# Self-attention phase: where the next batch's value projections join the queue of pending matmul jobs

A Trainium2 kernel in Tile, reviewed for correctness before it was run.

## The reference

~~~python
import numpy as np
import jax
import jax.numpy as jnp
def _softmax(x, axis=-1):
    return jax.nn.softmax(x, axis=axis)
def _gelu(x):
    return jax.nn.gelu(x, approximate=True)
def _silu(x):
    return jax.nn.silu(x)
def _sigmoid(x):
    return jax.nn.sigmoid(x)
def _layernorm(x, axis=-1, eps=1e-05):
    m = jnp.mean(x, axis=axis, keepdims=True)
    v = jnp.var(x, axis=axis, keepdims=True)
    return (x - m) / jnp.sqrt(v + eps)
def _scatter_add(tgt, idx, src, axis=0):
    return tgt.at[idx].add(src)
def _segment_sum(src, seg, n):
    return jax.ops.segment_sum(src, seg, n)
kernel_name = 'mk_decoder_preln_d1_seqx_r4_23ee3c'
def setup_inputs(seed: int=0):
    np.random.seed(seed)
    _w = jnp.asarray
    def _rec_inputs():
        import jax
        import jax.numpy as jnp
        _rk = jax.random.key(seed)
        x = 7.22e-05 + 1 * jax.random.normal(jax.random.fold_in(_rk, 1), (4, 512, 512), jnp.float32)
        _lenS = 512 - jax.random.randint(jax.random.fold_in(_rk, 7), (4,), 0, max(1, 512 // 4) + 1, jnp.int32)
        _lenS2 = 512 - jax.random.randint(jax.random.fold_in(_rk, 8), (4,), 0, max(1, 512 // 4) + 1, jnp.int32)
        _ctx_512P = jax.random.normal(jax.random.fold_in(_rk, 11), (4, 16, 128), jnp.float32)
        _ctx_512c = jax.random.dirichlet(jax.random.fold_in(_rk, 511), 0.3 * jnp.ones((16,), jnp.float32), (4, 512))
        _ctx_512t = jnp.einsum('bsk,bkd->bsd', _ctx_512c, _ctx_512P)
        _ctx_512t = _ctx_512t * jax.lax.rsqrt(jnp.mean(jnp.square(_ctx_512t)) + 1e-12) * 0.953939
        ctx_512 = -0.000514642 + 1.00011 * (_ctx_512t + 0.3 * jax.random.normal(jax.random.fold_in(_rk, 611), (4, 512, 128), jnp.float32))
        return (x, ctx_512)
    x, ctx_512 = _rec_inputs()
    def _L0_attn_setup():
        import jax, jax.numpy as jnp
        import numpy as np
        B, S, HID = (1, 1024, 512)
        NH, NKV, D = (16, 4, 128)
        QPG = NH // NKV
        GROUP = (QPG + 2) * D
        TOTAL = NKV * GROUP
        key = jax.random.key(seed)
        k0, k1, k2 = jax.random.split(key, 3)
        x = jax.random.normal(k0, (B, S, HID), dtype=jnp.float32)
        weight_qkv = jax.random.normal(k1, (TOTAL, HID), dtype=jnp.float32) * 0.02
        weight_proj = jax.random.normal(k2, (HID, NH * D), dtype=jnp.float32) * 0.02
        return {'x': x, 'weight_qkv': weight_qkv, 'weight_proj': weight_proj}
    _L0_attn_all = _L0_attn_setup()
    _L0_attn_in = {k: v for k, v in _L0_attn_all.items() if k in ('weight_qkv', 'weight_proj')}
    del _L0_attn_all
    def _L0_xattn_setup():
        import jax, jax.numpy as jnp
        import numpy as np
        import math
        NUM_Q_HEADS = 32
        NUM_KV_HEADS = 8
        key = jax.random.key(seed)
        k1, k2, k3 = jax.random.split(key, 3)
        B, S, E = (2, 512, 512)
        kv_E = NUM_KV_HEADS * (E // NUM_Q_HEADS)
        q = jax.random.normal(k1, (B, S, E), dtype=jnp.float32)
        k = jax.random.normal(k2, (B, S, kv_E), dtype=jnp.float32)
        v = jax.random.normal(k3, (B, S, kv_E), dtype=jnp.float32)
        return {'q': q, 'k': k, 'v': v}
    _L0_xattn_all = _L0_xattn_setup()
    _L0_xattn_in = {k: v for k, v in _L0_xattn_all.items() if k in ()}
    del _L0_xattn_all
    def _L0_ffn_setup():
        import jax, jax.numpy as jnp
        import numpy as np
        E = 8
        K = 2
        C = 512
        I = 352
        IS = I * 2
        B, T = (2, 512)
        key = jax.random.key(seed)
        ks = jax.random.split(key, 9)
        s = 0.02
        return {'x': jax.random.normal(ks[0], (B, T, C), dtype=jnp.float32), 'gate_w': jax.random.normal(ks[1], (E, C), dtype=jnp.float32) * s, 'w1': jax.random.normal(ks[2], (E, I, C), dtype=jnp.float32) * s, 'w2': jax.random.normal(ks[3], (E, I, C), dtype=jnp.float32) * s, 'w3': jax.random.normal(ks[4], (E, C, I), dtype=jnp.float32) * s, 'sw1': jax.random.normal(ks[5], (IS, C), dtype=jnp.float32) * s, 'sw2': jax.random.normal(ks[6], (IS, C), dtype=jnp.float32) * s, 'sw3': jax.random.normal(ks[7], (C, IS), dtype=jnp.float32) * s}
    _L0_ffn_all = _L0_ffn_setup()
    _L0_ffn_in = {k: v for k, v in _L0_ffn_all.items() if k in ('gate_w', 'w1', 'w2', 'w3', 'sw1', 'sw2', 'sw3')}
    del _L0_ffn_all
    return {'x': x, 'ctx_512': ctx_512, 'L0_attn_weight_qkv': _L0_attn_in['weight_qkv'], 'L0_attn_weight_proj': _L0_attn_in['weight_proj'], 'L0_ffn_gate_w': _L0_ffn_in['gate_w'], 'L0_ffn_w1': _L0_ffn_in['w1'], 'L0_ffn_w2': _L0_ffn_in['w2'], 'L0_ffn_w3': _L0_ffn_in['w3'], 'L0_ffn_sw1': _L0_ffn_in['sw1'], 'L0_ffn_sw2': _L0_ffn_in['sw2'], 'L0_ffn_sw3': _L0_ffn_in['sw3']}
def reference(x, ctx_512, L0_attn_weight_qkv, L0_attn_weight_proj, L0_ffn_gate_w, L0_ffn_w1, L0_ffn_w2, L0_ffn_w3, L0_ffn_sw1, L0_ffn_sw2, L0_ffn_sw3):
    import jax
    import jax.numpy as jnp
    def _L0_attn_ref(x, weight_qkv, weight_proj):
        import jax, jax.numpy as jnp
        import numpy as np
        B, S, HID = (1, 1024, 512)
        NH, NKV, D = (16, 4, 128)
        QPG = NH // NKV
        GROUP = (QPG + 2) * D
        TOTAL = NKV * GROUP
        b, s, _ = x.shape
        qkv = jnp.einsum('bsh,ph->bsp', x, weight_qkv).reshape(b, s, NKV, GROUP)
        q = qkv[..., :QPG * D].reshape(b, s, NKV, QPG, D)
        k = qkv[..., QPG * D:(QPG + 1) * D]
        v = qkv[..., (QPG + 1) * D:]
        scale = 1.0 / jnp.sqrt(jnp.float32(D))
        scores = jnp.einsum('bsgqd,btgd->bgqst', q, k) * scale
        causal = jnp.tril(jnp.ones((s, s), dtype=bool))
        scores = jnp.where(causal, scores, jnp.finfo(scores.dtype).min)
        attn = jax.nn.softmax(scores, axis=-1)
        out = jnp.einsum('bgqst,btgd->bsgqd', attn, v)
        out = out.reshape(b, s, NH * D)
        return jnp.einsum('bse,he->bsh', out, weight_proj)
    def _L0_xattn_ref(q, k, v):
        import jax, jax.numpy as jnp
        import numpy as np
        import math
        NUM_Q_HEADS = 32
        NUM_KV_HEADS = 8
        B, S, E = q.shape
        H, KV = (NUM_Q_HEADS, NUM_KV_HEADS)
        D = E // H
        G = H // KV
        scale = math.sqrt(D)
        qh = q.reshape(B, S, KV, G, D).transpose(0, 2, 3, 1, 4)
        kh = k.reshape(B, S, KV, D).transpose(0, 2, 1, 3)
        vh = v.reshape(B, S, KV, D).transpose(0, 2, 1, 3)
        scores = jnp.einsum('bkgsd,bktd->bkgst', qh, kh) / scale
        weights = jax.nn.softmax(scores, axis=-1)
        out = jnp.einsum('bkgst,bktd->bkgsd', weights, vh)
        return out.transpose(0, 3, 1, 2, 4).reshape(B, S, E)
    def _L0_ffn_ref(x, gate_w, w1, w2, w3, sw1, sw2, sw3):
        import jax, jax.numpy as jnp
        import numpy as np
        E = 8
        K = 2
        C = 512
        I = 352
        IS = I * 2
        B, T = (2, 512)
        Bq, Tq, Cq = x.shape
        xf = x.reshape(-1, Cq)
        logits = xf @ gate_w.T
        probs = jax.nn.softmax(logits.astype(jnp.float32), axis=-1)
        topk_p, topk_i = jax.lax.top_k(probs, K)
        comb = (jax.nn.one_hot(topk_i, E, dtype=jnp.float32) * topk_p[..., None]).sum(axis=1).astype(x.dtype)
        h1 = jnp.einsum('nc,eic->eni', xf, w1)
        h2 = jnp.einsum('nc,eic->eni', xf, w2)
        h = jax.nn.silu(h1) * h2
        eo = jnp.einsum('eni,eci->enc', h, w3)
        y = jnp.einsum('enc,ne->nc', eo, comb).reshape(Bq, Tq, Cq)
        sh = jax.nn.silu(xf @ sw1.T) * (xf @ sw2.T) @ sw3.T
        return y + sh.reshape(Bq, Tq, Cq)
    x = x + _L0_attn_ref(_layernorm(x, axis=-1), L0_attn_weight_qkv, L0_attn_weight_proj)
    x = x + _L0_xattn_ref(_layernorm(x, axis=-1), ctx_512, ctx_512)
    x = x + _L0_ffn_ref(_layernorm(x, axis=-1), L0_ffn_gate_w, L0_ffn_w1, L0_ffn_w2, L0_ffn_w3, L0_ffn_sw1, L0_ffn_sw2, L0_ffn_sw3)
    return x
_drawn_inputs = setup_inputs
def setup_inputs(seed=0):
    import zlib
    import numpy as np
    out = dict(_drawn_inputs(seed))
    spreads = {}
    factors = {'L0_ffn_gate_w': 7.285,
     'L0_ffn_w1': 6.287,
     'L0_ffn_w2': 6.159,
     'L0_ffn_w3': 6.161,
     'L0_ffn_sw1': 8.0,
     'L0_ffn_sw2': 8.0,
     'L0_ffn_sw3': 8.0}
    for name, (base, spread) in spreads.items():
        noise = np.random.default_rng([zlib.crc32(name.encode()), seed]).standard_normal(out[name].shape)
        drawn = base * np.exp(spread * noise) if base else spread * noise
        out[name] = jnp.asarray(drawn.astype(out[name].dtype))
    for name, factor in factors.items():
        out[name] = (out[name] * factor).astype(out[name].dtype)
    return out
~~~

## The kernel before

This version deadlocked:

~~~text
DeadlockException: Deadlock detected!
Tile cq_4370 (needed by I-4424, InstMemset from kernel.py::468) is waiting for a slot of tag 'wqk0' of pool 'wattn' (bufs=1); all of that tag's slots are held by wqk0_120.
Tile ck_4668 (needed by I-4721, InstMemset from kernel.py::468) is waiting for a slot of tag 'wqk1' of pool 'wattn' (bufs=1); all of that tag's slots are held by wqk1_133.
Tile cv_4971 (needed by I-4972, InstMemset from kernel.py::460) is waiting for a slot of tag 'wqk2' of pool 'wattn' (bufs=1); all of that tag's slots are held by wqk2_138.
Tile cxn_5245 (needed by I-5248, InstDMACopy from kernel.py::125) is waiting for a slot of tag 'wqk3' of pool 'wattn' (bufs=1); all of that tag's slots are held by wqk3_143.
Tile pq1_0_2_1557 (needed by I-1558, InstMatmult from kernel.py::125) is waiting for a slot of tag 'mm' of pool 'aps' (bufs=2); all of that tag's slots are held by pj0_2_3_1394, pv1_0_1529.
If the tiles on a line above must be live at the same time, raise bufs= for their tag or give some of them another tag.
  line 1323, in kernel: with tile.TileContext(nc) as tc:
~~~

Parts that the change does not touch are left out, as marked.

~~~python
from contextlib import ExitStack
import concourse.bass as bass
import concourse.tile as tile
from concourse import mybir
from concourse.masks import make_causal_mask, make_identity
from concourse._compat import with_exitstack
F32 = mybir.dt.float32
BF16 = mybir.dt.bfloat16
AF = mybir.ActivationFunctionType
ALU = mybir.AluOpType
AX = mybir.AxisListType
PSUM = bass.MemoryType.PSUM
P = 128
B, S, HID = 4, 512, 512
NT = S // P
NC = HID // P
NKV, QPG, D = 4, 4, 128
XKV, XG, XD = 8, 4, 16
E, I = 8, 352
IS = 2 * I
NI = -(-IS // P)
TT = B * NT
NTILE = (2 * B * S + E * (P - 1)) // P
COMMON = NTILE - 2
I32 = mybir.dt.int32
IC = [(0, 128), (128, 128), (256, 96)]
EPS = 1e-5
MASK = -3.0e38
# ... lines 29 to 44 left out
):
    nc = tc.nc
    const = ctx.enter_context(tc.tile_pool(name="const", bufs=1))
    xpool = ctx.enter_context(tc.tile_pool(name="xpool", bufs=1))
    small = ctx.enter_context(tc.tile_pool(name="small", bufs=4))
    ident = const.tile([P, P], F32, tag="ident", name="ident")
    make_identity(nc, ident)
    maskf = const.tile([P, P], F32, tag="maskf", name="maskf")
    make_causal_mask(nc, maskf, mask_val=MASK)
    ones16 = const.tile([P, P], BF16, tag="ones16", name="ones16")
    nc.gpsimd.memset(ones16, 1.0)
    tri16 = const.tile([P, P], BF16, tag="tri16", name="tri16")
# ... lines 57 to 65 left out
    column = const.tile([P, P], F32, tag="column", name="column")
# ... lines 67 to 73 left out
    back = const.tile([P, TT], F32, tag="back", name="back")
# ... lines 75 to 81 left out
    rownum = const.tile([P, 1], F32, tag="rownum", name="rownum")
# ... lines 83 to 89 left out
    mults = const.tile([P, TT], F32, tag="mults", name="mults")
# ... lines 91 to 97 left out
    tileno = const.tile([P, NTILE], F32, tag="tileno", name="tileno")
# ... lines 99 to 105 left out
    mhalf = const.tile([P, NT], F32, tag="mhalf", name="mhalf")
    nc.gpsimd.memset(mhalf, -0.5)
    before = const.tile([P, E, E], F32, tag="before", name="before")
# ... lines 109 to 132 left out
    xb = [xpool.tile([P, NT, HID], F32, tag=f"x{b}", name=f"x{b}") for b in range(B)]
    def norm_parts(b, dst, vector, gpsimd, engine):
        mv = small.tile([P, NT, 2], F32, tag="mv", name=f"mv{b}")
        def moments(s):
            st = small.tile([P, 6], F32, tag="st", name=f"st{b}_{s}")
            vector.bn_stats(st, xb[b][:, s, :])
            vector.bn_aggr(mv[:, s, :], st)
        rstd = small.tile([P, NT], F32, tag="rstd", name=f"rstd{b}")
# ... lines 141 to 157 left out
    QSCALE = float(1.0 / D**0.5)
    Q = 32
    CELL = [0, 4, 7, 9]
    fpool = ctx.enter_context(tc.tile_pool(name="ffn", bufs=1))
    dram = ctx.enter_context(tc.tile_pool(name="dram", bufs=1, space=bass.MemoryType.DRAM))
    normed = dram.tile([B * S + 1, HID], F32, tag="normed", name="normed")
    late_pj = ctx.enter_context(ExitStack())
    pj = late_pj.enter_context(tc.tile_pool(name="proj", bufs=1, side="right"))
    late_wp = ctx.enter_context(ExitStack())
    wp = late_wp.enter_context(tc.tile_pool(name="wattn", bufs=1))
    NB = 4
# ... lines 169 to 174 left out
    def five(tag, name, parts=(1,) * 5):
        t = wp.tile([P, 5 * S], F32, tag=tag, name=name)
        ends = [S * sum(parts[:k]) for k in range(len(parts) + 1)]
        return [t[:, i:j] for i, j in zip(ends, ends[1:])]
    def load_context(b, t):
# ... lines 180 to 185 left out
    def turn_tokens(s, xn, t):
        for c in range(NC):
            tensor.transpose(quarter(t, c), xn[:, c * P : (c + 1) * P], ident)
        scalar.copy(
            cxnT[:, :, s * P : (s + 1) * P], t.rearrange("p (c d) -> p c d", c=NC)
        )
    def pad_values(b):
# ... lines 193 to 207 left out
    with ExitStack() as ph:
        p2 = ph.enter_context(tc.tile_pool(name="a2", bufs=2))
        ps = ph.enter_context(tc.tile_pool(name="aps", bufs=2, space=PSUM))
# ... lines 211 to 213 left out
        wv = wp.tile([P, NC, NKV, D], F32, tag="wv", name="wv")
        wqk, wpr = [], []
        for g in range(NKV):
            t = wp.tile([P, NC, (QPG + 1) * D], F32, tag=f"wqk{g}", name=f"wqk{g}")
# ... lines 218 to 222 left out
            if g == 0:
                for c in range(NC):
                    nc.sync.dma_start(wv[:, c], wqkv_v[:, c, :, (QPG + 1) * D :])
            t = pj.tile([P, QPG, HID], F32, tag=f"wpr{g}", name=f"wpr{g}")
# ... lines 227 to 238 left out
        def norm(b, name):
            xns[b] = []
            def inputs(s):
                xns[b].append(p2.tile([P, HID], F32, tag="xn", name=f"{name}_{s}"))
                return xns[b][s]
            return norm_parts(b % B, inputs, vector, nc.gpsimd, vector)
        def norm_first():
            xns[0], parts = [], []
            def moments(s):
                st = small.tile([P, 6], F32, tag="st", name=f"fst{s}")
                mv = small.tile([P, 2], F32, tag="fmv", name=f"fmv{s}")
                rstd = small.tile([P, 1], F32, tag="frstd", name=f"frstd{s}")
# ... lines 251 to 255 left out
            def apply(s):
                mv, rstd = parts[s]
                xn = p2.tile([P, HID], F32, tag="xn", name=f"xn0_{s}")
# ... lines 259 to 268 left out
        def turn(b, s):
            if s == 0:
                xnTs[b] = p2.tile([P, NC, S], F32, tag="xnT", name=f"xnT{b}", bufs=1)
            t = ps.tile([P, NC, P], F32, tag="mm", name=f"xt{b}_{s}")
            for c in range(NC):
                tensor.transpose(t[:, c, :], xns[b][s][:, c * P : (c + 1) * P], ident)
            nc.scalar.copy(xnTs[b][:, :, s * P : (s + 1) * P], t)
        def product(name, operands, done):
            held = []
            def job(k, lhsT, rhs):
                if k == 0:
                    held.append(ps.tile([P, S], F32, tag="mm", name=name))
                tensor.matmul(
                    held[0], lhsT=lhsT, rhs=rhs, start=k == 0, stop=k == len(operands) - 1
                )
                if k == len(operands) - 1:
                    done(held[0])
            return [
# ... lines 287 to 289 left out
        def values(b):
            jobs = []
            vs[b] = dram.tile([NKV, Q, S // Q, D], F32, tag=f"vs{b}", name=f"vs{b}")
            for s in range(NT):
                def done(t, s=s):
                    v = p2.tile([P, HID], F32, tag="xn", name=f"v{b}_{s}")
# ... lines 296 to 301 left out
                jobs += product(
                    f"pv{b}_{s}",
                    [
# ... lines 305 to 307 left out
                        )
                        for c in range(NC)
                    ],
                    done,
                )
            return jobs
        def spread(b, g):
            v4 = p2.tile([P, S // Q, D], F32, tag="v4", name=f"v4_{b}_{g}", bufs=1)
# ... lines 316 to 318 left out
        def project(b, g, h):
            def done(t):
                if h == QPG:
                    kT = p2.tile([P, S], F32, tag="kT", name=f"kT{b}_{g}")
                    nc.scalar.copy(kT, t)
                    kTs[b, g] = kT
                else:
                    qT = p2.tile([P, S], F32, tag="qT", name=f"qT{b}_{g}_{h}", bufs=3)
                    nc.scalar.mul(qT, t, QSCALE)
                    qTs[b, g, h] = qT
            return product(
                f"pq{b}_{g}_{h}",
                [(wqk[g][:, c, h * D : (h + 1) * D], xnTs[b][:, c, :]) for c in range(NC)],
                done,
            )
        def output(b, g):
            jobs = []
            for s in range(NT if b < B - 1 else 1):
                xs = xb[b][:, s, :]
                jobs += product(
                    f"pj{b}_{g}_{s}",
                    [
                        (outs[b, g][h][:, s * P : (s + 1) * P], wpr[g][:, h, :])
                        for h in range(QPG)
                    ],
                    lambda t, xs=xs: nc.vector.tensor_tensor(xs, t, xs, ALU.add),
                )
            return jobs
        def scores(u):
            b, g, h = u
            qT, kT = qTs.pop(u), kTs[b, g]
            pr = [
                p2.tile(
                    [P, (i + 1) * P],
                    F32,
                    tag=f"pr{i}",
                    name=f"pr{b}_{g}_{h}_{i}",
                    bufs=PRB[i],
                )
                for i in range(NT)
            ]
            nmx = small.tile([P, NT], F32, tag="nmx", name=f"nmx{b}_{g}_{h}")
            sm = small.tile([P, NT], F32, tag="sm", name=f"sm{b}_{g}_{h}")
            def part(i):
                n = (i + 1) * P
                sc = ps.tile([P, S], F32, tag="sc", name=f"sc{b}_{g}_{h}_{i}")
                tensor.matmul(
                    sc[:, :n], lhsT=qT[:, i * P : n], rhs=kT[:, :n], start=True, stop=True
                )
                nc.vector.tensor_tensor(
                    sc[:, i * P : n], sc[:, i * P : n], maskf, ALU.add
                )
                nc.vector.tensor_reduce(
                    nmx[:, i : i + 1], sc[:, :n], AX.X, ALU.max, negate=True
                )
                nc.scalar.activation(
                    pr[i],
                    sc[:, :n],
                    AF.Exp,
                    bias=nmx[:, i : i + 1],
                    accum_out=sm[:, i : i + 1],
                )
            def divide():
                rs = small.tile([P, NT], F32, tag="rs", name=f"rs{b}_{g}_{h}")
                vector.reciprocal(rs, sm)
                for i in range(NT):
                    vector.tensor_scalar(pr[i], pr[i], rs[:, i : i + 1], None, ALU.mult)
            def turn_blocks():
                if h == 0:
                    turned[b, g] = p2.tile(
                        [P, QPG, 10, P], F32, tag="prT", name=f"prT{b}_{g}", bufs=1
                    )
                to = turned[b, g][:, h]
                for i in range(NT):
                    for j in range(0, i + 1, 2):
                        c = CELL[j] + i - j
                        n = min(2, i + 1 - j)
                        step = 3 if j == 0 else 1
                        vector.transpose(
                            to[:, c : c + step * (n - 1) + 1 : step, :],
                            pr[i][:, j * P : (j + n) * P],
                        )
            return [lambda i=i: part(i) for i in range(NT)], divide, turn_blocks
        def attend(b, g):
            w, v4 = turned.pop((b, g)), v4s.pop((b, g))
            po = ps.tile([P, P // Q, QPG, NT, Q], F32, tag="po", name=f"po{b}_{g}", bufs=1)
            for n in range(S // Q):
                j, k = divmod(n, P // Q)
                for a in range(P // Q):
                    rows = slice(a * Q, (a + 1) * Q)
                    tensor.matmul(
                        po[:, a, :, j:, :],
                        lhsT=v4[rows, n, :],
                        rhs=w[rows, :, CELL[j] : CELL[j] + NT - j, k * Q : (k + 1) * Q],
                        start=n == 0,
                        stop=n == S // Q - 1,
                    )
            for h in range(QPG):
                o = pj.tile([P, S], F32, tag="oT", name=f"oT{b}_{g}_{h}", bufs=NKV * QPG)
                nc.scalar.copy(
                    o.rearrange("p (i a r) -> p a i r", i=NT, r=Q), po[:, :, h]
                )
                outs.setdefault((b, g), []).append(o)
        units = [(b, g, h) for b in range(B) for g in range(NKV) for h in range(QPG)]
        pinned = True
        apply = norm_first()
        pinned = False
        idle = ps.tile([P, P // Q, QPG, NT, Q], F32, tag="po", name="idle", bufs=1)
        idle = idle[:, 0].rearrange("p h i r -> p (h i r)")
        def keep_busy(count):
            for _ in range(count):
                tensor.transpose(idle[:, 0:P], ident, ident)
        for s, count in enumerate((20, 8, 9, 4)):
            keep_busy(count)
            turn(0, s)
            if s + 2 < NT:
                pinned = True
                apply(s + 2)
                pinned = False
        keep_busy(5)
        for job in project(0, 0, QPG) + project(0, 0, 0):
            job()
        waiting, ahead, norms = values(0), [], []
        def enter_tile(s):
            t = ps.tile([P, S], F32, tag="mm", name=f"tx0_{s}")
            if s < 0:
                turn_context(0, t)
            else:
                turn_tokens(s, xns[B][s], t)
        def claim_queries():
            nonlocal cqTs
            *cqTs, t = five("wqk0", "cq")
            load_context(0, t)
        def claim_keys():
            nonlocal ckTs, ctxT
            *ckTs, ctxT = five("wqk1", "ck")
        def claim_values():
            nonlocal rows0, rows1
            *some, t = five("wqk2", "cv", (2, 2, 1))
            vpad.extend(v.rearrange("p (s k d) -> p s k d", s=NT, k=XKV) for v in some)
            rows0, rows1 = t[0:XG], t[32 : 32 + XG]
            nc.gpsimd.memset(rows0, 0.0)
            nc.gpsimd.memset(rows1, 1.0)
            nc.sync.dma_start(normed[B * S : B * S + 1], rows0[0:1, :])
        def claim_tokens():
            nonlocal cxnT
            cxnT = wp.tile([P, NC, S], F32, tag="wv", name="cxnT")
        def clear(some, n):
            for t in some()[2 * n : 2 * n + 2]:
                nc.gpsimd.memset(t, 0.0)
        def clear_values(n):
            nc.gpsimd.memset(vpad[n], 0.0)
            nc.gpsimd.memset(vpad[n][:, :, :, XD : XD + 1], 1.0)
        def ones():
            for t in ckTs:
                nc.sync.dma_start(heads(t)[:, XD, :], rows1)
        early = {
            (1, 0): [claim_queries],
            (1, 1): [lambda: clear(lambda: cqTs, 0)],
            (1, 2): [lambda: clear(lambda: cqTs, 1)],
            (1, 3): [claim_tokens],
            (2, 0): [claim_keys],
            (2, 1): [lambda: clear(lambda: ckTs, 0)],
            (2, 2): [lambda: clear(lambda: ckTs, 1)],
            (3, 0): [claim_values],
            (3, 1): [lambda: clear_values(0), ones],
            (3, 2): [lambda: clear_values(1)],
            (3, 3): [lambda: pad_values(0)],
        }
        for _ in range(2):
            waiting.pop(0)()
        PRB = [2, 2, 1, 1]
        LAST = (2, 3, 3, 2)
        def quota(b, g, h):
            if b == 0:
                return ((5, 5, 4, 0) if g == 0 else (3, 5, 5, 3))[h]
            if b < B - 1 or g == 0:
                return ((3, 7, 6, 4) if g == 0 else (3, 6, 6, 4))[h]
            return LAST[h]
        for n, u in enumerate(units):
            b, g, h = u
            between, divide, turn_blocks = scores(u)
            turns = []
            if b > 0 and (g, h) == (0, 0):
                waiting[:0] = values(b)
            if b == B - 1 and g * QPG + h > 10:
                turns = [(lambda s: lambda: enter_tile(s))(g * QPG + h - 12)]
            if (g, h) == (1, 0):
                norms = norm(b + 1, f"xn{b + 1}")
            if h + 1 < QPG:
                ahead = project(b, g, h + 1)
            elif g + 1 < NKV:
                ahead = project(b, g + 1, QPG) + project(b, g + 1, 0)
            elif b + 1 < B:
                turns = [lambda s=s: turn(b + 1, s) for s in range(NT)]
            whole = len(turns) == NT
            some = waiting[: quota(b, g, h)]
            del waiting[: len(some)]
            def fill(count):
                for _ in range(count):
                    if whole and some or not ahead:
                        jobs = some
                    else:
                        jobs = ahead
                    if jobs:
                        jobs.pop(0)()
            for k in range(NT):
                between[k]()
                if turns:
                    turns.pop(0)()
                    if whole and 0 < k < NT - 1:
                        pinned = True
                        norms.pop(0)()
                        pinned = False
                    if whole and not turns:
                        ahead = project(b + 1, 0, QPG) + project(b + 1, 0, 0)
                if not whole or k == NT - 1:
                    fill(1)
            if h == 0 and n > 0:
                b_, g_, _ = units[n - 1]
                attend(b_, g_)
                waiting += output(b_, g_)
                if g > 0:
                    spread(b, g)
            fill(len(ahead) + len(some))
            pinned = True
            divide()
            turn_blocks()
            if len(norms) > 2 or norms and b == B - 1 and g * QPG + h > 12:
                norms.pop(0)()
            pinned = False
            if (g, h) == (0, 2):
                spread(b, 0)
            if b == B - 1:
                for job in early.get((g, h), []):
                    job()
        for job in waiting:
            job()
        prepare(0)
        attend(B - 1, NKV - 1)
        last_outs = [outs[B - 1, g] for g in range(NKV)]
    probs = fpool.tile([P, TT, E], F32, tag="probs", name="probs")
    ranks = fpool.tile([P, TT, E], F32, tag="ranks", name="ranks")
    gate = fpool.tile([P, NC, E], F32, tag="gate", name="gate")
    HALF = P // 2
    late_sh = ctx.enter_context(ExitStack())
    def open_shared():
        nonlocal sh, sw12, swl, sw3, hT
        sh = late_sh.enter_context(tc.tile_pool(name="shared", bufs=1, side="right"))
        sw12 = sh.tile([P, NC, 2, IS - HALF], F32, tag="sw12", name="sw12")
        swl = sh.tile([P, NC, 2, HALF], F32, tag="swl", name="swl")
        sw3 = sh.tile([P, NI, HID], F32, tag="sw3", name="sw3")
        hT = [sh.tile([P, S], F32, tag=f"hT{j}", name=f"shT{j}") for j in range(NI)]
        w12 = [w.rearrange("(c p) i -> p c i", p=P) for w in (sw1T, sw2T)]
        moves = []
        for j in range(NI - 1):
            cols = slice(j * P, (j + 1) * P)
            moves += [(sw12[:, :, k, cols], w12[k][:, :, cols]) for k in range(2)]
        moves += [(swl[:, :, k, :], w12[k][:, :, IS - HALF :]) for k in range(2)]
        moves += [(sw3[:, j, :], sw3T[j * P : (j + 1) * P]) for j in range(NI - 1)]
        moves.append((sw3[HALF:, NI - 1, :], sw3T[IS - HALF :]))
        return [lambda to=to, of=of: sync.dma_start(to, of) for to, of in moves]
    sh = sw12 = swl = sw3 = hT = None
    fnTs = {}
    soon = []
    def group(jobs, bank, name, operands, done):
        held = []
        for k, (lhsT, rhs) in enumerate(operands):
            def job(k=k, lhsT=lhsT, rhs=rhs):
                if k == 0:
                    held.append(bank(name))
                tensor.matmul(
                    held[0], lhsT=lhsT, rhs=rhs, start=k == 0, stop=k == len(operands) - 1
                )
                if k == len(operands) - 1:
                    done(held[0])
            jobs.append(job)
    def add_to(b, s, store=False):
        def add(t):
            xs = xb[b][:, s, :]
            vector.tensor_tensor(xs, t, xs, ALU.add)
            if store:
                sync.dma_start(out[b, s * P : (s + 1) * P, :], xs)
        return add
    def shared_jobs(b, bank):
        jobs = []
        fn = fnTs[b]
        for j in range(NI - 1):
            sl = []
            def gate_(t, j=j, sl=sl):
                sl.append(sh.tile([P, S], F32, tag="sl", name=f"sl{b}_{j}", bufs=2))
                scalar.activation(sl[0], t, AF.Tanh, scale=0.5)
                vector.scalar_tensor_tensor(sl[0], sl[0], 1.0, t, ALU.add, ALU.mult)
            def mul(t, j=j, sl=sl):
                vector.scalar_tensor_tensor(hT[j], t, 0.5, sl[0], ALU.mult, ALU.mult)
            for k, done in enumerate((gate_, mul)):
                group(
                    jobs,
                    bank,
                    f"sh{b}_{j}_{k}",
                    [
                        (sw12[:, c, k, j * P : (j + 1) * P], fn[:, c, :])
                        for c in range(NC)
                    ],
                    done,
                )
        def both(t):
            sl = sh.tile([P, S], F32, tag="sl", name=f"sl{b}_l", bufs=2)
            scalar.activation(sl[:HALF], t[:HALF], AF.Tanh, scale=0.5)
            vector.scalar_tensor_tensor(
                sl[HALF:], sl[:HALF], 1.0, t[:HALF], ALU.add, ALU.mult
            )
            soon.append(
                lambda: vector.scalar_tensor_tensor(
                    hT[NI - 1][HALF:], t[HALF:], 0.5, sl[HALF:], ALU.mult, ALU.mult
                )
            )
        group(
            jobs,
            bank,
            f"sh{b}_l",
            [(swl[:, c].rearrange("p k i -> p (k i)"), fn[:, c, :]) for c in range(NC)],
            both,
        )
        for s in range(NT):
            cols = slice(s * P, (s + 1) * P)
            group(
                jobs,
                bank,
                f"sy{b}_{s}",
                [(hT[j][:, cols], sw3[:, j, :]) for j in range(NI - 1)]
                + [(hT[NI - 1][HALF:, cols], sw3[HALF:, NI - 1, :])],
                add_to(b, s, True),
            )
        return jobs
    with ExitStack() as ph:
        p1 = ph.enter_context(tc.tile_pool(name="c1", bufs=1))
        p2 = ph.enter_context(tc.tile_pool(name="c2", bufs=2))
        ps = ph.enter_context(tc.tile_pool(name="cps", bufs=1, space=PSUM))
        NU = B * XKV
        xn, *more = five("wqk3", "cxn", (4, 1))
        xn = xn.rearrange("p (s d) -> p s d", s=NT)
        for b in range(2, B):
            more.append(p1.tile([P, S], F32, tag=f"ctx{b}", name=f"ctx{b}"))
        for b in range(1, B):
            load_context(b, more[b - 1])
        sync.dma_start(gate, gateT.rearrange("(c p) e -> p c e", p=P))
        def single(name):
            return ps.tile([P, S], F32, tag="s1", name=name, bufs=3)
        def enter(b):
            parts = norm_parts(b, lambda s: xn[:, s, :], vector, gpsimd, gpsimd)
            apply = parts[NT + 1 :]
            parts[NT + 1 :] = [lambda: [job() for job in apply]]
            return parts + [lambda: pad_values(b)], [
                lambda: turn_context(b, single(f"tc{b}"))
            ] + [
                lambda s=s: turn_tokens(s, xn[:, s, :], single(f"tx{b}_{s}"))
                for s in range(NT)
            ]
        nmxs = {}
        def row_maxima(n, step, mm, tag="s1"):
            q, k = cqTs[n % NB], ckTs[n % NB]
            s, gp = divmod(step, 2)
            if step == 0:
                nmxs[n] = p2.tile([P, NT, XG], F32, tag="nmx", name=f"cnmx{n}")
            scs = [
                ps.tile([P, S], F32, tag=tag, name=f"s1_{n}_{step}_{i}", bufs=3)
                for i in range(2)
            ]
# ... lines 688 to 705 left out
        def shift(n):
# ... lines 707 to 710 left out
            m = p2.tile([NT * XG, P], F32, tag="m", name=f"cm{n}")
# ... lines 712 to 717 left out
        def weights(n, step, mm, tag="s2"):
            q, k = cqTs[n % NB], ckTs[n % NB]
            t, gp = step // 2, 1 - step % 2
            scs = [
                ps.tile([P, S], F32, tag=tag, name=f"s2_{n}_{step}_{i}", bufs=3)
                for i in range(2)
            ]
            ws = [
                p2.tile([P, S], F32, tag="w", name=f"w{n}_{step}_{i}", bufs=10)
# ... lines 727 to 753 left out
        def take(n, po):
            oT = p2.tile([P, S], F32, tag="oT", name=f"coT{n}")
            scalar.copy(oT, po)
            return oT
        def add_heads(n, oT):
# ... lines 759 to 763 left out
            rs = p2.tile([P, NT, XG], F32, tag="rs", name=f"crs{n}")
            vector.reciprocal(rs, t[:, :, :, XD])
            o = p2.tile([P, NT, XG, XD], F32, tag="o", name=f"co{n}")
# ... lines 767 to 774 left out
        def route(b):
# ... lines 776 to 780 left out
            def tokens(s):
                if s == 0:
                    fnTs[b] = sh.tile([P, NC, S], F32, tag="fnT", name=f"fnT{b}")
                t = single(f"tf{b}_{s}")
                for c in range(NC):
                    tensor.transpose(quarter(t, c), xn[:, s, c * P : (c + 1) * P], ident)
                scalar.copy(
                    fnTs[b][:, :, s * P : (s + 1) * P],
                    t.rearrange("p (c d) -> p c d", c=NC),
                )
                if s == NT - 1:
# ... lines 792 to 795 left out
        def logits(b, bank, then):
            held = []
            def part(s):
                if s == 0:
                    t = bank(f"lg{b}")[:, 0 : NT * E]
                    held.append(t.rearrange("p (s e) -> p s e", e=E))
                for c in range(NC):
                    tensor.matmul(
                        held[0][:, s, :],
                        lhsT=fnTs[b][:, c, s * P : (s + 1) * P],
                        rhs=gate[:, c, :],
                        start=c == 0,
                        stop=c == NC - 1,
                    )
                if s == NT - 1:
                    then(held[0])
            return [lambda s=s: part(s) for s in range(NT)]
        def choose(b, lg):
            full = [P, NT, E, E]
            mx = small.tile([P, NT], F32, tag="gmx", name=f"gmx{b}")
            pb = p1.tile([P, NT, E], F32, tag="pb", name=f"pb{b}", bufs=2)
            gt = p1.tile(full, F32, tag="gt", name=f"gt{b}")
            ge = p1.tile(full, F32, tag="ge", name=f"ge{b}")
# ... lines 819 to 845 left out
        LAG = 14
        SWAP = 8 * XKV + 24
        spare = ["fill", "s2", "s2", "s2"]
        def bank(name):
            tag = "fill" if busy else spare[0]
            spare.append(spare.pop(0))
            return ps.tile([P, S], F32, tag=tag, name=name, bufs=3 if tag == "s2" else 1)
# ... lines 853 to 873 left out
        def catch_up():
            run(soon, len(soon))
        def finish(pair):
            gather(*pair)
# ... lines 878 to 889 left out
        for i in range(LAG, NU * 8):
# ... lines 891 to 893 left out
            if i == SWAP:
                run(fill, len(fill))
                late_pj.close()
                loads = open_shared()
# ... lines 898 to 906 left out
            if whole:
                run(fill, -(-2 * len(fill) // (SWAP - i)) if i < SWAP else 2)
            elif last is not None:
                oT = finish(last) or oT
# ... lines 911 to 922 left out
            if mstep == 0:
                nextpo = ps.tile([P, S], F32, tag="po", name=f"cpo{m}")
# ... lines 925 to 948 left out
        for i in range(NU * 8 - LAG, NU * 8, 2):
# ... lines 950 to 959 left out
            if mstep == 0:
                po = ps.tile([P, S], F32, tag="po", name=f"cpo{m}")
# ... lines 962 to 970 left out
        add_heads(*oT)
        run(jobs, len(jobs))
        parts, tokens = route(B - 1)
        run(parts, len(parts))
        while len(fill) > 24:
            run(fill, 1)
            catch_up()
# ... lines 978 to 985 left out
        parts[NT - 1]()
        run(chosen, len(chosen))
        run(fill, len(fill))
        pinned = pinned_mm = False
    late_wp.close()
    wall = ctx.enter_context(tc.tile_pool(name="wall", bufs=1))
    w1all = wall.tile([P, E, NC, I], F32, tag="w1all", name="w1all")
    w2all = wall.tile([P, E, NC, I], F32, tag="w2all", name="w2all")
    slots, gains = [], []
    with ExitStack() as ph:
        ps = ph.enter_context(tc.tile_pool(name="dps", bufs=1, space=PSUM))
        pd = ph.enter_context(ExitStack())
        p2 = pd.enter_context(tc.tile_pool(name="d2", bufs=1))
        sel = p2.tile([P, TT, E], BF16, tag="sel", name="sel")
        nc.vector.tensor_scalar(sel, ranks, 1.5, None, ALU.is_lt)
        pos = ps.tile([P, TT, E], F32, tag="pos", name="pos")
# ... lines 1002 to 1010 left out
        tot = ps.tile([P, E], F32, tag="tot", name="tot")
# ... lines 1012 to 1015 left out
        full = p2.tile([P, E, TT], F32, tag="full", name="full")
# ... lines 1017 to 1022 left out
        ntile = p2.tile([P, E], F32, tag="ntile", name="ntile")
        nc.vector.tensor_reduce(ntile, full, AX.X, ALU.add)
        ahead = p2.tile([P, E, E], F32, tag="ahead", name="ahead")
# ... lines 1026 to 1028 left out
        first = p2.tile([P, E], F32, tag="first", name="first")
        nc.vector.tensor_reduce(first, ahead, AX.X, ALU.add)
        end = p2.tile([P, E], F32, tag="end", name="end")
        nc.vector.tensor_tensor(end, first, ntile, ALU.add)
        past = p2.tile([P, NTILE, E], F32, tag="past", name="past")
# ... lines 1034 to 1039 left out
        whose = p2.tile([P, NTILE], F32, tag="whose", name="whose")
        nc.vector.tensor_reduce(whose, past, AX.X, ALU.add)
        whole = fpool.tile([P, NTILE], I32, tag="whole", name="whole")
        nc.vector.tensor_copy(whole, whose)
        owner = fpool.tile([P, NTILE], I32, tag="owner", name="owner")
        nc.vector.tensor_scalar(owner, whose, float(E - 1), None, ALU.min)
        nc.vector.tensor_scalar(first, first, float(P), None, ALU.mult)
        slot = p2.tile([P, TT, E], F32, tag="slot", name="slot")
# ... lines 1048 to 1050 left out
        for k in range(2):
            mine = p2.tile([P, TT, E], F32, tag="mine", name=f"mine{k}")
# ... lines 1053 to 1055 left out
            at = p2.tile([P, TT], F32, tag="at", name=f"at{k}")
            nc.vector.tensor_reduce(at, mine, AX.X, ALU.add)
            t = fpool.tile([P, TT], I32, tag=f"slots{k}", name=f"slots{k}")
# ... lines 1059 to 1063 left out
            t = fpool.tile([P, TT], F32, tag=f"gains{k}", name=f"gains{k}")
# ... lines 1065 to 1067 left out
        both = p2.tile([P, TT2], I32, tag="both", name="both")
# ... lines 1069 to 1071 left out
        for op, value in ((ALU.bitwise_and, P - 1), (ALU.arith_shift_right, 7)):
            i = p2.tile([P, TT2], I32, tag=f"i{value}", name=f"i{value}")
            nc.vector.tensor_scalar(i, both, value, None, op)
            f = p2.tile([P, TT2], F32, tag=f"f{value}", name=f"f{value}")
# ... lines 1076 to 1078 left out
        pick = ps.tile([P, 5, NTILE], F32, tag="pick", name="pick")
        for k in range(2):
            half = slice(k * TT, (k + 1) * TT)
            at_place = p2.tile([P, TT, P], BF16, tag="at_place", name=f"at_place{k}")
            in_tile = p2.tile([P, TT, NTILE], BF16, tag="in_tile", name=f"in_tile{k}")
            nums = p2.tile([P, TT, 5, NTILE], BF16, tag="nums", name=f"nums{k}")
# ... lines 1085 to 1104 left out
            for i in range(3):
                g = p2.tile([P, TT], BF16, tag=f"g{i}", name=f"g{k}_{i}")
# ... lines 1107 to 1113 left out
                if i < 2:
                    left = p2.tile([P, TT], F32, tag=f"left{i}", name=f"left{k}_{i}")
# ... lines 1116 to 1125 left out
        own = p2.tile([P, NTILE], F32, tag="own", name="own")
        nc.vector.tensor_scalar(own, pick[:, 0], float(B * S), None, ALU.add)
        picked = fpool.tile([P, NTILE], I32, tag="picked", name="picked")
        nc.vector.scalar_tensor_tensor(picked, pick[:, 1], float(P), own, ALU.mult, ALU.add)
        gain = fpool.tile([P, NTILE], F32, tag="gain", name="gain")
# ... lines 1131 to 1134 left out
        rx = ctx.enter_context(tc.tile_pool(name="rx", bufs=2))
# ... lines 1136 to 1139 left out
        def gather_rows(t):
            xg = rx.tile([P, HID], F32, tag="xg", name=f"xg{t}", bufs=4)
# ... lines 1142 to 1148 left out
        def turn_rows(t, ps, bufs=2):
            xT = rx.tile([P, NC, P], F32, tag="xT", name=f"xT{t}")
            bank = ps.tile([P, NC, P], F32, tag="t", name=f"xt{t}", bufs=bufs)
            for c in range(NC):
                tensor.transpose(bank[:, c, :], xgs[t][:, c * P : (c + 1) * P], ident)
            nc.scalar.copy(xT, bank)
            xTs[t] = xT
        jobs = shared_jobs(
            B - 1, lambda name: ps.tile([P, S], F32, tag="fill", name=name, bufs=4)
        )
        for job in jobs[:-12]:
            job()
            run(soon, len(soon))
        for t in range(3):
            gather_rows(t)
# ... lines 1164 to 1169 left out
    with ExitStack() as ph:
        wl = ph.enter_context(tc.tile_pool(name="wall3", bufs=1, side="right"))
        p2 = ph.enter_context(tc.tile_pool(name="r2", bufs=2))
        ps = ph.enter_context(tc.tile_pool(name="rps", bufs=2, space=PSUM))
        w3all = wl.tile([P, E, len(IC), HID], F32, tag="w3all", name="w3all")
# ... lines 1175 to 1191 left out
        def project(t, e, w, tag):
            h = ps.tile([P, I], F32, tag=tag, name=f"{tag}_{t}")
            for c in range(NC):
                tensor.matmul(
                    h,
                    lhsT=xTs[t][:, c, :],
                    rhs=w[:, e, c, :],
                    start=c == 0,
                    stop=c == NC - 1,
                )
            return h
        def turn_hidden(t, hm):
            ht = ps.tile([P, len(IC), P], F32, tag="ht", name=f"ht{t}", bufs=1)
            for ic, (i0, m) in enumerate(IC):
                tensor.transpose(ht[:m, ic, :], hm[:, i0 : i0 + m], ident)
            hT = p2.tile([P, len(IC), P], F32, tag="hT", name=f"hT{t}")
# ... lines 1208 to 1210 left out
        def leave(t, e, hT):
            y = ps.tile([P, HID], F32, tag="y", name=f"y{t}", bufs=1)
            for ic, (_, m) in enumerate(IC):
                tensor.matmul(
# ... lines 1215 to 1217 left out
                    start=ic == 0,
                    stop=ic == len(IC) - 1,
                )
            yo = p2.tile([P, HID], F32, tag="yo", name=f"yo{t}")
# ... lines 1222 to 1231 left out
        BEHIND = 4
        pinned_mm = True
        late = []
        for t in range(COMMON):
# ... lines 1236 to 1239 left out
            sl = p2.tile([P, I], F32, tag="sl", name=f"sl{t}")
            nc.scalar.activation(sl, h1, AF.Silu)
            count = 0 if t < BEHIND else 2 if len(late) > 1 and t % 4 == 0 and t > 8 else 1
            now, late = late[:count], late[count:]
            turned = [(u, o, turn_hidden(u, hm)) for u, o, hm in now[:1]]
# ... lines 1245 to 1247 left out
            hm = p2.tile([P, I], F32, tag="hm", name=f"hm{t}", bufs=BEHIND + 2)
# ... lines 1249 to 1269 left out
        with tc.If(w < E):
            for t in range(COMMON, NTILE):
                gather_rows(t)
            for t in range(COMMON, NTILE):
# ... lines 1274 to 1276 left out
                sl = p2.tile([P, I], F32, tag="sl", name=f"sl{t}")
                nc.scalar.activation(sl, h1, AF.Silu)
                h2 = project(t, e, w2all, "h2")
                hm = p2.tile([P, I], F32, tag="hm", name=f"hm{t}", bufs=BEHIND + 2)
# ... lines 1281 to 1294 left out
):
# ... lines 1296 to 1313 left out
    for name, a in laid.items():
        a = np.ascontiguousarray(a)
        arrays[f"in_{name}"] = a
        args.append(
            nc.dram_tensor(
# ... lines 1319 to 1321 left out
    args.append(nc.dram_tensor("out_0", (B, S, HID), F32, kind="ExternalOutput").ap())
# ... lines 1323 to 1327 left out
~~~

## The change

The attention phase fills gaps between score blocks with single-matmul jobs from a queue, `waiting`. Each group of four jobs accumulates into one bank of the two-slot tag `mm`. At the first unit of each later batch, the value projections should go ahead of the older output projections, but a group that has already begun should finish first so that it does not keep its bank. The code takes the begun group's leftover as `len(waiting) % NC` and inserts `values(b)` right behind it.

~~~diff
--- before.py
+++ after.py
@@ -499,9 +499,10 @@
             b, g, h = u
             between, divide, turn_blocks = scores(u)
             turns = []
             if b > 0 and (g, h) == (0, 0):
-                waiting[:0] = values(b)
+                begun = len(waiting) % NC
+                waiting[begun:begun] = values(b)
             if b == B - 1 and g * QPG + h > 10:
                 turns = [(lambda s: lambda: enter_tile(s))(g * QPG + h - 12)]
             if (g, h) == (1, 0):
                 norms = norm(b + 1, f"xn{b + 1}")
~~~

## The check

The check is the build for the chip, then a run in the instruction-level simulator with its race detector on. The run must end, and the outputs must be finite and agree with the reference within bounds. The ways it can end:

A. it passes
B. a data race: two accesses to the same memory (SBUF, PSUM or DRAM) that nothing orders, a PSUM bank conflict among them
C. a semaphore race: a wait that different increments can meet, or an increment or clear that is not ordered with a wait and can change what the wait sees
D. deadlock or hang: instructions wait on each other for ever, whether the build finds the cycle, the simulator stops, or the run times out
E. NaN or inf turns up in an output or on the way
F. wrong values: finite, but they differ from the reference by more than the check allows
G. a read of memory that was never written or still holds another tile's data, or an access out of bounds
H. the build refuses the kernel: no space, an operand or instruction that the hardware rules do not allow, or a check of the builder such as low-precision accumulation
I. the chip stops the program with an error

## The review, before the run

**PSUM tag `mm`, two slots (the reported deadlock).** Every group in `waiting` has four jobs: NC for `pv`, QPG for `pj`. Jobs leave only from the front, so `len(waiting) % NC` is exactly what remains of the open group.

Queue lengths for batch 0:
- From 16 value jobs, 2 run before the loop and quotas 5, 5, 4 drain the rest.
- Each later head group adds 16 at h = 0. Quotas 5, 5, 3 leave 3, and the next unit's 3 clear them.
- Unit (0,3,3) therefore ends with 3 jobs queued and `pj0_2_3` open. This matches the old message.

With the change, unit (1,0,0) has `begun = 3` and its quota of 3 closes `pj0_2_3`. From then on at most one queued group is open, beside one `ahead` group, one `turn` or one `enter_tile`. `ahead` is empty while the turns run. Two slots suffice.

**Other slots.**
- `oT` has 16 slots. The backlog never reaches back to the group whose slots `attend` takes. Safe.
- `wv` is reclaimed at (3,1,3). The last `pv3` job runs at (3,0,3). Safe.
- `wqk0..2` are claimed after their last `project`. Their lines in the old report follow from the blocked queue.
- `xn` has two slots. `v1_3` now comes one unit later, still before the applies of `norm(2)`. Safe.

**DRAM tile `vs{b}` (least trust).** `values(b)` writes it from `done`, which runs only after the fourth matmul of each `pv{b}_{s}`. `spread(b, 0)` loads `v4` and is called at the end of unit h = 2 by `if (g, h) == (0, 2): spread(b, 0)`. Its body is left out, but its tile `[P, S // Q, D]` and the shape `[NKV, Q, S // Q, D]` leave `vs[b]` as the natural source. All 16 value jobs must therefore be traced by then.

The quotas for g = 0 are (3, 7, 6, 4), and 3 + 7 + 6 = 16. That is exactly the value jobs when they sit at the front of the queue. Batch 0 is balanced the same way: 2 + 5 + 5 + 4 = 16.

The insertion behind `begun` jobs uses up part of that budget:

| batch | queue at (b,0,0) | begun | value jobs done before `spread(b, 0)` |
|---|---|---|---|
| 1 | 3 | 3 | 13 of 16 |
| 2 | 6 | 2 | 14 of 16 |
| 3 | 9 | 1 | 15 of 16 |

In batch 1:
- Unit h = 0 spends its 3 jobs on `pj0_2_3`.
- Unit h = 1 runs `pv1_0` and three jobs of `pv1_1`.
- Unit h = 2 finishes `pv1_1`, runs `pv1_2` and issues one job of `pv1_3`.
- `spread(1, 0)` is then traced, while the `done` of `pv1_3` comes only at h = 3.

Tile derives dependencies from trace order, so the late write becomes a write-after-read and the load does not wait for it. There is no race, but the load takes bytes of `vs1` that nothing has written. Each batch has its own tile, so no older data lies there.

The missing tokens are 384–511, which are `v4[:, 12:16]`. `attend(1, 0)` uses them as `lhsT` for n = 12..15, with `j = 3`, so they enter `po[:, a, :, 3:, :]`. They pass through `oT` and `pj1_0_3` into `xb[1][:, 3, :]`. Groups 1 to 3 are loaded after `pv1_3` and are sound. Batches 2 and 3 repeat the fault for group 0.

Never-written memory holds NaN in the simulator, so NaN should reach the matmuls and the output. The alternative is that the load itself is refused as an unwritten read.

**Numerics, shapes, semaphores.** The same instructions are issued with the same operands, in another order. Tile derives every semaphore. The accumulation flags stay within a group, and each group has its own bank.

Chances: A 3, B 2, C 1, D 6, E 47, F 5, G 34, H 1, I 1.

Forecast: E.

## The result

The version produced NaN or inf.

~~~text
NonfiniteError: vs1_1428 has 16384 nan elements, 25%
~~~

## The repair

A later version passed the same check. Against the failing version:

~~~diff
--- before.py
+++ after.py
@@ -482,45 +482,48 @@
             (2, 2): [lambda: clear(lambda: ckTs, 1)],
             (3, 0): [claim_values],
             (3, 1): [lambda: clear_values(0), ones],
             (3, 2): [lambda: clear_values(1)],
             (3, 3): [lambda: pad_values(0)],
         }
         for _ in range(2):
             waiting.pop(0)()
         PRB = [2, 2, 1, 1]
+        owed = len(waiting)
         LAST = (2, 3, 3, 2)
         def quota(b, g, h):
             if b == 0:
                 return ((5, 5, 4, 0) if g == 0 else (3, 5, 5, 3))[h]
             if b < B - 1 or g == 0:
                 return ((3, 7, 6, 4) if g == 0 else (3, 6, 6, 4))[h]
             return LAST[h]
         for n, u in enumerate(units):
             b, g, h = u
             between, divide, turn_blocks = scores(u)
             turns = []
             if b > 0 and (g, h) == (0, 0):
                 begun = len(waiting) % NC
                 waiting[begun:begun] = values(b)
+                owed = begun + NT * NC
             if b == B - 1 and g * QPG + h > 10:
                 turns = [(lambda s: lambda: enter_tile(s))(g * QPG + h - 12)]
             if (g, h) == (1, 0):
                 norms = norm(b + 1, f"xn{b + 1}")
             if h + 1 < QPG:
                 ahead = project(b, g, h + 1)
             elif g + 1 < NKV:
                 ahead = project(b, g + 1, QPG) + project(b, g + 1, 0)
             elif b + 1 < B:
                 turns = [lambda s=s: turn(b + 1, s) for s in range(NT)]
             whole = len(turns) == NT
-            some = waiting[: quota(b, g, h)]
+            some = waiting[: max(quota(b, g, h), owed if h == 2 else 0)]
             del waiting[: len(some)]
+            owed -= len(some)
             def fill(count):
                 for _ in range(count):
                     if whole and some or not ahead:
                         jobs = some
                     else:
                         jobs = ahead
                     if jobs:
                         jobs.pop(0)()
             for k in range(NT):
~~~

## Which parts matter

Each of these was run through the same check:

- only the part of the repair at lines 491 to 491 (from `LAST = (2, 3, 3, 2)`) of the failing version: produced NaN or inf, as before
- only the part of the repair at lines 505 to 505 (from `if b == B - 1 and g * QPG + h > 10:`) of the failing version: produced NaN or inf, as before
- the repair without its part at lines 505 to 505 (from `if b == B - 1 and g * QPG + h > 10:`) of the failing version: produced NaN or inf, as before
- the repair without its part at lines 516 to 518 (from `some = waiting[: quota(b, g, h)]`) of the failing version: produced NaN or inf, as before

## Why

**The fault.** The change inserts the value jobs behind the open group: `waiting[begun:begun] = values(b)`. It leaves the quota that pays for them as it was. In `quota`, the g = 0 row for later batches is `(3, 7, 6, 4)`. Its first three entries sum to 16, which is exactly the NT * NC = 16 jobs of `values(b)`. Those three units are all the time there is, because `if (g, h) == (0, 2):` is followed by `spread(b, 0)`.

At unit (1,0,0) the queue holds 3 jobs, the rest of `pj0_2_3`, so `begun` is 3.

| unit | quota | jobs run |
|---|---|---|
| h = 0 | 3 | the rest of `pj0_2_3` |
| h = 1 | 7 | `pv1_0`, three jobs of `pv1_1` |
| h = 2 | 6 | last job of `pv1_1`, all of `pv1_2`, one job of `pv1_3` |

Only 13 value jobs have run when `spread(1, 0)` is traced. `product` calls `done` at the last operand, so the `done` of `pv1_3` comes in unit h = 3. Tile orders accesses as they are traced, so the load does not wait for that later write.

The message fits to the element. 16384 elements at 25% means an access of 65536. That is Q * (S // Q) * D = 32 * 16 * 128, one of the NKV groups of `vs1`. 16384 is 128 tokens times D = 128, one token tile, which is the output of `pv1_3` for one group. Only the load for group 0 comes before that `done`.

**The repair.** It keeps the `begun` lines and adds a count.

- `owed = begun + NT * NC` sets the debt of a batch, 19 in batch 1.
- `some = waiting[: max(quota(b, g, h), owed if h == 2 else 0)]` settles it at h = 2, and `owed -= len(some)` counts it down. In batch 1 it goes 19, 16, 9, and h = 2 takes 9 jobs instead of 6. `fill(len(ahead) + len(some))` runs all of them before `spread(1, 0)`.
- `owed = len(waiting)` before the loop gives the name a value, 14. In batch 0 it is 4 at h = 2, equal to the quota, so no count changes there.

This cures the fault: all four `done` calls are traced before the load, so the load depends on the writes. For units with h = 2 and g > 0, `owed` is no longer positive and the quota decides.

The runs of parts agree. The first assignment alone and the batch assignment alone each still give NaN or inf, since nothing reads `owed`. Without the batch assignment, `owed` is already below zero in batch 1, and the quota of 6 stands. Without the lines that use it, nothing changes. The batch assignment and the lines that use `owed` are therefore both needed. Dropping only `owed = len(waiting)` was not run; by the code, `owed -= len(some)` would then have no value to start from in the first unit.

The three extra jobs per batch also stop the backlog from growing. By the quotas, each later full batch now takes 80 jobs for 80 added, where it took 77. So `begun` is 3 in batches 2 and 3 as well (counted from the code, not run separately).

**Not settled.** The bodies of `spread` and of the value `done` are not printed. That they load and store `vs` is inferred from the shapes and the message. Batches 2 and 3 of the failing version would lack 2 and 1 jobs by the same count, but the run shows no failure beyond `vs1`.

## On a chip

Yes: the load would still be issued ahead of the last value tile's write, and group 0 of batch 1 would use whatever bytes HBM held there for tokens 384–511, which by the mask spoils the query rows 384–511. This rests on the order in the code; no chip run is shown, and old bytes may be finite, so the harm could be silently wrong values instead of NaN.

## The review in hindsight

The review was right, and the step that decided it was setting 3 + 7 + 6 = 16 against 16 value jobs plus `begun`, with `spread(b, 0)` at h = 2 as the deadline. Its figure of 13 of 16 leaves `pv1_3` as the one missing tile, which is the message's 25%. It also took the shape of `vs{b}` as ground to name the likely source of `v4`, and the message agrees with that.

One detail was less exact. It expected that "NaN should reach the matmuls and the output". The tool named `vs1` itself, the tile being loaded, which is nearer to the alternative it gave of an objection at the load. Its account of batches 2 and 3 is sound by count, but no run shows it.

## What to carry to other kernels

When queued work is moved back to free a slot, check every consumer that relies on a count of jobs done by a certain step. A quota that sums exactly to the work needed has no room for even one job inserted ahead. Where the framework derives dependencies from trace order, a consumer traced before its producer gets no wait, so count producer jobs up to the line that traces the consumer, in each batch.
